# A change to a kernel

A Trainium2 kernel in raw Bass. Each change is traced through the code before it is run; then its result is given, and at the end why.

## The kernel

This version passes the check below. Parts that the changes do not touch are left out, as marked.

~~~python
import concourse.bass as bass
from concourse import mybir
from contextlib import ExitStack
def build_gps_block(nc, io, out):
    f32, i32 = mybir.dt.float32, mybir.dt.int32
    ALU, ACT, AX = mybir.AluOpType, mybir.ActivationFunctionType, mybir.AxisListType
    P = 128
    N, D = io["x"].shape
    E = io["src"].shape[0]
    L = io["L0_gnn_W1"].shape[0]
    NE, _, F = io["L0_ffn_W1"].shape
    HD = D // 8
    EPS = 1e-5
    KD = D // P
    KF = F // P
    NT = -(-N // P)
    LAST = N - (NT - 1) * P
    CUT = [(0, 512), (512, 512), (1024, N - 1024)]
    TILES_OF_CUT = [range(0, 4), range(4, 8), range(8, NT)]
    U = 4
    CE = U * P
    NC = -(-E // CE)
    FULL = E // CE
    TAIL = E - FULL * CE
    assert NC == FULL + 1 and 0 < TAIL <= P and FULL % 3 == 0
    ITER = FULL // 3
    WIN = 32
    NW = -(-N // WIN)
    AW = N + WIN + 2
    FAR = 4000.0
    BIG = 8000.0
    SPANS = [(2 * j, 2) for j in range(NT)] + [(2 * NT + j, 1) for j in range(ITER - 2 * NT)]
    PIECES = len(SPANS)
    OUT_TILES = [range(j * NT // (PIECES - NT), (j + 1) * NT // (PIECES - NT)) for j in range(PIECES - NT)]
    def rows(t):
        return LAST if t == NT - 1 else P
    with ExitStack() as ctx:
        def sb(name, shape, dt=f32):
            return ctx.enter_context(nc.sbuf_tensor(name, shape, dt))
        def sem(name):
            return ctx.enter_context(nc.semaphore(name))
        table = nc.dram_tensor("x_table", [N, D], f32).ap()
# ... lines 43 to 47 left out
        ew1 = ring[:, 0:NE * KD * F].rearrange("p (e k f) -> p e k f", e=NE, k=KD)
        onehot = sb("onehot", [P, (FULL * U + 1) * WIN])
        oh = onehot[:, :].rearrange("p (t j) -> p t j", j=WIN)
        ew2 = onehot[:, 0:NE * KF * D].rearrange("p (e k f) -> p e k f", e=NE, k=KF)
        aggT = sb("aggT", [P, KD, AW])
# ... lines 53 to 64 left out
        mix = sb("mix", [P, NT, D])
        edge_rows = mix[0:NC, 0:7, :]
        relT = mix[:, 8, 0:NC * U].rearrange("p (c u) -> p c u", u=U)
        we_bc = sb("we_bc", [P, D])
# ... lines 69 to 84 left out
        ident = sb("ident", [P, P])
        iota_i = sb("iota_i", [P, WIN], i32)
        iota = sb("iota", [P, WIN])
        ones = sb("ones", [P, P])
        pad_i = sb("pad_i", [P, 1], i32)
# ... lines 90 to 99 left out
        ksum = sb("ksum", [P, KD])
        f_oh = sb("f_oh", [P, U, WIN])
        f_rem = sb("f_rem", [P, U])
        ws = sb("ws", [P, KD, NE])
# ... lines 104 to 106 left out
        ps = [ctx.enter_context(nc.psum_tensor(f"ps{i}", [P, 512], f32)) for i in range(8)]
# ... lines 108 to 140 left out
        got = [sem(f"got{k}") for k in range(3)]
        summed = sem("summed")
        relu_done = sem("relu_done")
        window_done = sem("window_done")
# ... lines 145 to 149 left out
        slow_oh = sem("slow_oh")
        slow_win = sem("slow_win")
        slow_add = sem("slow_add")
        slow_go = sem("slow_go")
        stats_ready = sem("stats_ready")
# ... lines 155 to 159 left out
        kv_taken = sem("kv_taken")
        kvblk_ready = sem("kvblk_ready")
        nd_done = sem("nd_done")
        att_ready = sem("att_ready")
        proj_done = sem("proj_done")
        mix_done = sem("mix_done")
        mm1_done = sem("mm1_done")
        shift_ready = sem("shift_ready")
        z_ready = sem("z_ready")
        mm2_done = sem("mm2_done")
        x_ready = sem("x_ready")
        rowT = sem("rowT")
        staged = sem("staged")
        x2_ready = sem("x2_ready")
        lnT = sem("lnT")
        lnT_out = sem("lnT_out")
        logits_done = sem("logits_done")
        l_exp_in = sem("l_exp_in")
        l_exp = sem("l_exp")
        gate_ready = sem("gate_ready")
        gateT_done = sem("gateT_done")
        gateT_out = sem("gateT_out")
        gb_done = sem("gb_done")
        gb_taken = sem("gb_taken")
        h_done = sem("h_done")
        h_ready = sem("h_ready")
        y_done = sem("y_done")
        y_taken = sem("y_taken")
        block = ctx.enter_context(nc.Block())
        NPAR = L * KD
        @block.sync
        def _(sp):
            sp.wait_ge(pads_ready, 1)
            sp.dma_start(xrow[:, 0:NT - 1, :], io["x"][0:(NT - 1) * P, :].rearrange("(t p) d -> p t d", p=P)).then_inc(x_loaded, 16)
            sp.dma_start(xrow[0:LAST, NT - 1, :], io["x"][(NT - 1) * P:N, :]).then_inc(x_loaded, 16)
            sp.wait_ge(pads_ready, 4)
            for j, name in ((0, "src"), (1, "dst"), (2, "edge_weight1")):
                flat = io[name] if name != "edge_weight1" else io[name].rearrange("e a -> (e a)")
                dst = edge_rows[:, j, :] if name == "edge_weight1" else edge_rows[:, j, :].bitcast(i32)
                sp.dma_start(dst[0:FULL, :], flat[0:FULL * CE].rearrange("(c e) -> c e", e=CE)).then_inc(edges_loaded, 16)
                sp.dma_start(dst[FULL:NC, 0:TAIL], flat[FULL * CE:E].rearrange("(c e) -> c e", c=1)).then_inc(edges_loaded, 16)
            for a, name in enumerate(("b1", "gamma", "beta", "b2")):
                sp.dma_start(params_row[a * NPAR:(a + 1) * NPAR, :],
                             io["L0_gnn_" + name].rearrange("l (c p) -> (l c) p", p=P)).then_inc(small_loaded, 16)
            sp.dma_start(params_row[4 * NPAR:, :], io["L0_ffn_b1"].rearrange("e (c p) -> (e c) p", p=P)).then_inc(small_loaded, 16)
            sp.dma_start(eps_bc[:, :], io["L0_gnn_eps"].rearrange("(a l) -> a l", a=1).to_broadcast([P, L])).then_inc(small_loaded, 16)
            sp.dma_start(be_bc[:, :], io["L0_gnn_be"][0:1, :].to_broadcast([P, D])).then_inc(be_loaded, 16)
            sp.dma_start(we_bc[:, :], io["L0_gnn_We"][0, :, :].to_broadcast([P, D])).then_inc(we_loaded, 16)
            sp.dma_start(wq, io["L0_mix_Wq"].rearrange("(k p) n -> p k n", p=P)).then_inc(mixw_loaded, 16)
            sp.dma_start(wk, io["L0_mix_Wk"].rearrange("(k p) n -> p k n", p=P)).then_inc(mixw_loaded, 16)
            sp.dma_start(wv[:, :, :], io["L0_mix_Wv"].rearrange("(k p) n -> p k n", p=P)).then_inc(mixw_loaded, 16)
            sp.dma_start(qkbias[:, 0:D], io["L0_mix_bq"].rearrange("(a n) -> a n", a=1)).then_inc(mixw_loaded, 16)
            sp.dma_start(qkbias[:, D:], io["L0_mix_bk"].rearrange("(a n) -> a n", a=1)).then_inc(mixw_loaded, 16)
            sp.dma_start(bv_bc, io["L0_mix_bv"].rearrange("(a n) -> a n", a=1).to_broadcast([P, D])).then_inc(mixw_loaded, 16)
            for t in range(NT):
                sp.wait_ge(xp_ready, t + 1)
                sp.dma_start(table[t * P:t * P + rows(t), :], xplus[0:rows(t), t, :]).then_inc(table_stored[t % 2], 16)
            sp.dma_start(bp_bc[:, :], io["L0_mix_bp"].rearrange("(a n) -> a n", a=1).to_broadcast([P, D])).then_inc(bp_loaded, 16)
            sp.wait_ge(qkv_done, 3 * NT)
            sp.dma_start(wp, io["L0_mix_Wp"].rearrange("(k p) n -> p k n", p=P)).then_inc(wp_loaded, 16)
            sp.dma_start(w2[:, :, :], io["L0_gnn_W2"][0].rearrange("(k p) n -> p k n", p=P)).then_inc(w2_loaded, 16)
            for t in range(NT):
                if t == 0:
                    sp.wait_ge(kvblk_ready, 1)
                else:
                    sp.wait_ge(mix_done, t)
                sp.dma_start(xtile[0:rows(t), :], io["x"][t * P:t * P + rows(t), :]).then_inc(xtile_loaded, 16)
            sp.wait_ge(mix_done, NT)
            sp.dma_start(w1[:, :, :], io["L0_gnn_W1"][0].rearrange("(k p) n -> p k n", p=P)).then_inc(w1_loaded, 16)
            with sp.Fori(1, L) as l:
                sp.wait_ge(summed, l * NC)
                sp.dma_start(we_bc[:, :], io["L0_gnn_We"].rearrange("l a d -> (l a) d")[bass.ds(l, 1), :].to_broadcast([P, D])).then_inc(we_loaded, 16)
                sp.dma_start(be_bc[:, :], io["L0_gnn_be"][bass.ds(l, 1), :].to_broadcast([P, D])).then_inc(be_loaded, 16)
                sp.wait_ge(mm1_done, l * 4)
                sp.dma_start(w1[:, :, :], io["L0_gnn_W1"].rearrange("l (k p) n -> p (l k) n", p=P)[:, bass.ds(l * KD, KD), :]).then_inc(w1_loaded, 16)
                sp.wait_ge(mm2_done, l * 12)
                sp.dma_start(w2[:, :, :], io["L0_gnn_W2"].rearrange("l (k p) n -> p (l k) n", p=P)[:, bass.ds(l * KD, KD), :]).then_inc(w2_loaded, 16)
                for t in range(NT):
                    sp.wait_ge(staged, (l - 1) * NT + t + 1)
                    sp.dma_start(table[t * P:t * P + rows(t), :], stage[0:rows(t), t % 2, :]).then_inc(table_stored[t % 2], 16)
            sp.wait_ge(mm1_done, (L - 1) * 4 + 1)
            for e in range(NE):
                sp.dma_start(ew1[:, e, :, :], io["L0_ffn_W1"][e].rearrange("(k p) f -> p k f", p=P)).then_inc(ffn_loaded, 16)
                sp.dma_start(ew2[:, e, :, :], io["L0_ffn_W2"][e].rearrange("(k p) f -> p k f", p=P)).then_inc(ffn_loaded, 16)
            sp.dma_start(b2rows, io["L0_ffn_b2"]).then_inc(b2_loaded, 16)
            sp.dma_start(ws[:, :, :], io["L0_ffn_Ws"].rearrange("(k p) e -> p k e", p=P)).then_inc(b2_loaded, 16)
            sp.dma_start(bs_bc[:, :], io["L0_ffn_bs"].rearrange("(a e) -> a e", a=1).to_broadcast([P, NE])).then_inc(b2_loaded, 16)
            for t in range(NT):
                sp.wait_ge(y_taken, (NE - 1) * NT + t + 1)
                sp.dma_start(out[t * P:t * P + rows(t), :], mix[0:rows(t), t, :]).then_inc(out_stored, 16)
            sp.wait_ge(out_stored, NT * 16)
        @block.gpsimd
        def _(gp):
            gp.memset(xrow[:, NT - 1, :], 0.0).then_inc(pads_ready, 1)
            gp.memset(edge_rows[:, 0, :], 0.0).then_inc(pads_ready, 1)
            gp.memset(edge_rows[:, 1, :].bitcast(i32), int(FAR)).then_inc(pads_ready, 1)
            gp.memset(edge_rows[:, 2, :], 0.0).then_inc(pads_ready, 1)
            gp.memset(ident[:, :], 0.0).then_inc(iota_made, 1)
            gp.memset(ones[:, :], 1.0).then_inc(iota_made, 1)
            gp.iota(iota_i[:, :], [[1, WIN]], base=0, channel_multiplier=0).then_inc(iota_made, 1)
            gp.wait_ge(iota_made, 3)
            gp.affine_select(out=ident[:, :], in_=ident[:, :], compare_op=ALU.not_equal, fill=1.0, base=0,
                             pattern=[[-1, P]], channel_multiplier=1).then_inc(ident_ready, 1)
            def gather(k, u, done):
                gp.indirect_dma_start(out=gathered[:, k, u, :], out_offset=None, in_=table[:, :],
                                      in_offset=bass.IndirectOffsetOnAxis(ap=idx_slot[:, k, u:u + 1], axis=0)
                                      ).then_inc(done, 16)
            def messages(l):
                for b in range(2):
                    gp.wait_ge(table_stored[b], (l + 1) * (NT // 2) * 16)
                gp.wait_ge(idx_ready, l * NC + 3)
                gp.sem_inc(gather_go)
                with gp.Fori(0, ITER) as i:
                    for k in range(3):
                        gp.wait_ge(idx_ready, l * NC + i * 3 + k + 1)
                        gp.sem_inc(gather_go)
                        for u in range(U):
                            gather(k, u, got[k])
                gp.wait_ge(idx_ready, l * NC + FULL + 1)
                gp.sem_inc(gather_go)
                gather(0, 0, got[0])
                left = gp.value_load(left_i[0:1, 0:1], min_val=0, max_val=1)
                with gp.If(left > 0):
                    with gp.Fori(0, NC) as c:
                        gp.wait_ge(slow_idx, l * NC + c + 1)
                        gp.sem_inc(gather_go)
                        for u in range(U):
                            gather(0, u, slow_got)
            gp.wait_ge(prep_done, 1)
            gp.wait_ge(prepT, NT)
            gp.sem_inc(gather_go)
            messages(0)
            with gp.Fori(1, L) as l:
                messages(l)
        @block.vector
        def _(v):
            n = [0]
            def step(ins):
                ins.then_inc(dve, 1)
                n[0] += 1
                v.wait_ge(dve, n[0])
            def root_of_var(mvv, cnt, s):
                step(v.tensor_scalar(sc[:, 0, 0:cnt], mvv, EPS, None, ALU.add))
                v.sem_inc(root_in)
                v.wait_ge(act_root, s)
                step(v.reciprocal(sc[:, 2, 0:cnt], sc[:, 1, 0:cnt]))
                step(v.tensor_tensor(sc[:, 4, 0:cnt], sc[:, 0, 0:cnt], sc[:, 2, 0:cnt], ALU.mult))
                step(v.tensor_tensor(sc[:, 5, 0:cnt], sc[:, 4, 0:cnt], sc[:, 2, 0:cnt], ALU.mult))
                step(v.tensor_scalar(sc[:, 6, 0:cnt], sc[:, 5, 0:cnt], -0.5, 1.5, ALU.mult, ALU.add))
                step(v.tensor_tensor(sc[:, 3, 0:cnt], sc[:, 2, 0:cnt], sc[:, 6, 0:cnt], ALU.mult))
            v.wait_ge(x_loaded, 32)
            for t in range(NT):
                step(v.bn_stats(stats[:, t, :], xrow[:, t, :]))
                step(v.bn_aggr(mv[:, t, :], stats[:, t, :]))
            root_of_var(mv[:, :, 1], NT, 1)
            v.wait_ge(be_loaded, 16)
            for t in range(NT):
                ins = v.tensor_scalar(xrow[:, t, :], xrow[:, t, :], mv[:, t, 0:1], sc[:, 3, t:t + 1], ALU.subtract, ALU.mult)
                ins.then_inc(ln_ready, 1)
                v.wait_ge(ln_ready, t + 1)
                v.tensor_tensor(xplus[:, t, :], xrow[:, t, :], be_bc[:, :], ALU.add).then_inc(xp_ready, 1)
            v.wait_ge(edges_loaded, 96)
            step(v.tensor_copy(edge_rows[:, 3, :], edge_rows[:, 0, :].bitcast(i32)))
            step(v.tensor_copy(edge_rows[:, 4, :], edge_rows[:, 1, :].bitcast(i32)))
            step(v.tensor_reduce(edge_sc[:, 0:1], edge_rows[:, 4, :], AX.X, ALU.min))
            step(v.tensor_scalar(edge_rows[:, 5, :], edge_rows[:, 4, :], edge_sc[:, 0:1], None, ALU.subtract))
            step(v.tensor_scalar(edge_rows[:, 6, :], edge_rows[:, 5, :], float(WIN), BIG, ALU.is_lt, ALU.mult))
            step(v.tensor_tensor(edge_rows[:, 6, :], edge_rows[:, 6, :], edge_rows[:, 4, :], ALU.add))
            step(v.tensor_reduce(edge_sc[:, 1:2], edge_rows[:, 6, :], AX.X, ALU.min))
            v.sem_inc(edges_ready)
            v.wait_ge(iota_made, 3)
            step(v.tensor_copy(iota[:, :], iota_i[:, :]))
            def chunked(m):
                return ps[m][:, 0:U * NC].rearrange("p (u c) -> p c u", u=U)
            v.wait_ge(edgeT, 4)
            step(v.tensor_copy(idxT[:, 0:NC, :], chunked(0)))
            step(v.tensor_copy(idxT[:, NC:NC + 2, :], idxT[:, 1:3, :]))
            v.sem_inc(idxT_ready)
            step(v.tensor_copy(wT[:, :, :], chunked(1)))
            step(v.tensor_copy(relT, chunked(2)))
            step(v.tensor_copy(remT[:, :, :], chunked(3)))
            v.wait_ge(edgeT, 5)
            step(v.tensor_copy(base_i[:, :], ps[4][0:1, 0:NC]))
            step(v.tensor_copy(left_f[:, 0:NC], ps[4][0:1, P:P + NC]))
            step(v.tensor_reduce(left_f[:, NC:NC + 1], left_f[:, 0:NC], AX.X, ALU.min))
            step(v.tensor_scalar(left_i[:, :], left_f[:, NC:NC + 1], FAR, None, ALU.is_lt))
            step(v.tensor_copy(params[:, :], ps[5][:, 0:4 * NPAR + NE * KF]))
            nt1 = FULL * U + 1
            rel = mix[:, 8, 0:nt1].unsqueeze(2).to_broadcast([P, nt1, WIN])
            step(v.tensor_tensor(oh, iota[:, :].unsqueeze(1).to_broadcast([P, nt1, WIN]), rel, ALU.is_equal))
            v.wait_ge(small_loaded, 96)
            step(v.tensor_scalar(eps1[:, :], eps_bc[:, :], 1.0, None, ALU.add))
            step(v.memset(aggT[:, :, N:AW], 0.0))
            v.wait_ge(xnT_ready, NT)
            for k in range(KD):
                step(v.tensor_scalar(aggT[:, k, 0:N], xT[:, k, :], eps1[:, 0:1], None, ALU.mult))
            v.sem_inc(flushed)
            v.sem_inc(flushed)
            v.sem_inc(flushed)
            v.sem_inc(prep_done)
            prep_steps = n[0]
            def add_edges(l, k, c, uses, first, tiles=U):
                v.wait_ge(got[k], uses)
                for u in range(tiles):
                    ins = v.scalar_tensor_tensor(out=gathered[:, k, u, :], in0=we_bc[:, :], scalar=wT[:, bass.ds(c, 1), u:u + 1].rearrange("p a b -> p (a b)"),
                                                 in1=gathered[:, k, u, :], op0=ALU.mult, op1=ALU.add)
                ins.then_inc(summed, 1)
            def flush(l, k, c):
                base = v.value_load(base_i[0:1, bass.ds(c, 1)], min_val=0, max_val=N - 1)
                v.wait_ge(window_done, l * NC + c + 4)
                v.wait_ge(flushed, l * (NC + 1) + 3 + c)
                at = aggT[:, :, bass.ds(base, WIN)]
                v.tensor_tensor(at, ps[k][:, 0:KD * WIN].rearrange("p (a b) -> p a b", a=KD), at, ALU.add).then_inc(flushed, 1)
            GOT0 = ITER * U * 16 + 16
            GOT = ITER * U * 16
            def piece(l, lo, count):
                with v.Fori(lo, lo + count) as i:
                    for k in range(3):
                        c = i * 3 + k
                        add_edges(l, k, c, l * (GOT0 if k == 0 else GOT) + i * (U * 16) + U * 16, 0)
                        flush(l, (k + 1) % 3, c - 2)
            def messages(l, beside):
                v.wait_ge(we_loaded, l * 16 + 16)
                add_edges(l, 0, 0, l * GOT0 + U * 16, 0)
                add_edges(l, 1, 1, l * GOT + U * 16, 0)
                add_edges(l, 2, 2, l * GOT + U * 16, 0)
                flush(l, 0, 0)
                if beside:
                    for j, (lo, count) in enumerate(SPANS):
                        if j >= NT:
                            beside(j)
                        first = 1 if j == 0 else 0
                        piece(l, lo + first, count - first)
                        if j < NT:
                            beside(j)
                else:
                    piece(l, 1, ITER - 1)
                add_edges(l, 0, FULL, (l + 1) * GOT0, 0, tiles=1)
                for c in range(FULL - 2, NC):
                    flush(l, c % 3, c)
            def general(l):
                left = v.value_load(left_i[0:1, 0:1], min_val=0, max_val=1)
                with v.If(left > 0):
                    with v.Fori(0, NC) as c:
                        v.wait_ge(slow_got, (l * NC + c + 1) * U * 16)
                        for u in range(U):
                            ins = v.scalar_tensor_tensor(out=gathered[:, 0, u, :], in0=we_bc[:, :], scalar=wT[:, bass.ds(c, 1), u:u + 1].rearrange("p a b -> p (a b)"),
                                                         in1=gathered[:, 0, u, :], op0=ALU.mult, op1=ALU.add)
                        ins.then_inc(slow_sum, 1)
                        v.tensor_copy(f_rem[:, :], remT[:, bass.ds(c, 1), :].rearrange("p a u -> p (a u)")).then_inc(slow_add, 1)
                        with v.Fori(0, NW) as w:
                            done = (l * NC + c) * (2 * NW + 1) + w * 2
                            v.wait_ge(slow_add, done + 1)
                            v.tensor_tensor(f_oh[:, :, :], iota[:, :].unsqueeze(1).to_broadcast([P, U, WIN]),
                                            f_rem[:, :].unsqueeze(2).to_broadcast([P, U, WIN]), ALU.is_equal).then_inc(slow_oh, 1)
                            v.wait_ge(slow_oh, (l * NC + c) * NW + w + 1)
                            v.tensor_scalar(f_rem[:, :], f_rem[:, :], float(WIN), None, ALU.subtract).then_inc(slow_add, 1)
                            v.wait_ge(slow_win, (l * NC + c) * NW + w + 1)
                            at = aggT[:, :, bass.ds(w * WIN, WIN)]
                            v.tensor_tensor(at, ps[0][:, 0:KD * WIN].rearrange("p (a b) -> p a b", a=KD), at, ALU.add).then_inc(slow_add, 1)
            def batch_norm(l, base):
                n0 = [0]
                def bstep(ins):
                    ins.then_inc(dve, 1)
                    n0[0] += 1
                    v.wait_ge(dve, base + n0[0])
                bstep(v.tensor_copy(cur[:, :, :], par[:, :, bass.ds(l * KD, KD)]))
                for fo in range(KD):
                    v.wait_ge(mm1_done, l * 4 + fo + 1)
                    for s, (a, w) in enumerate(CUT):
                        bstep(v.bn_stats(stats[:, s, :], ps[2 + 3 * (fo % 2) + s][:, 0:w]))
                    v.sem_inc(stats_ready)
                    bstep(v.bn_aggr(mv[:, fo, :], stats[:, 0:3, :]))
                    bstep(v.tensor_scalar(sc[:, 0, 0:1], mv[:, fo, 1:2], EPS, None, ALU.add))
                    v.sem_inc(root_in)
                    bstep(v.tensor_tensor(sc[:, 7, fo:fo + 1], mv[:, fo, 0:1], cur[:, 0, fo:fo + 1], ALU.add))
                    bstep(v.tensor_tensor(sc[:, 7, fo:fo + 1], cur[:, 0, fo:fo + 1], sc[:, 7, fo:fo + 1], ALU.subtract))
                    v.wait_ge(act_root, l * 4 + fo + 2)
                    bstep(v.reciprocal(sc[:, 2, 0:1], sc[:, 1, 0:1]))
                    bstep(v.scalar_tensor_tensor(out=sc[:, 5, 0:1], in0=sc[:, 0, 0:1], scalar=sc[:, 2, 0:1], in1=sc[:, 2, 0:1], op0=ALU.mult, op1=ALU.mult))
                    bstep(v.tensor_scalar(sc[:, 6, 0:1], sc[:, 5, 0:1], -0.5, 1.5, ALU.mult, ALU.add))
                    bstep(v.scalar_tensor_tensor(out=sc[:, 3, fo:fo + 1], in0=sc[:, 2, 0:1], scalar=sc[:, 6, 0:1], in1=cur[:, 1, fo:fo + 1], op0=ALU.mult, op1=ALU.mult))
                    bstep(v.scalar_tensor_tensor(out=sc[:, 4, fo:fo + 1], in0=sc[:, 7, fo:fo + 1], scalar=sc[:, 3, fo:fo + 1], in1=cur[:, 2, fo:fo + 1], op0=ALU.mult, op1=ALU.add))
                    v.sem_inc(shift_ready)
                return n0[0]
            def attention(j):
                if j < NT:
                    r = rows(j)
                    for m, (bank, shape, dst) in enumerate(((3, None, None), (4, None, None))):
                        v.wait_ge(qkv_done, 3 * j + m + 1)
                        pr = P if m == 0 else r
                        src = ps[bank][0:pr, :]
                        if m == 0 and r < P:
                            src = src.rearrange("p (c n) -> p c n", n=P)[:, :, 0:r]
                        tmp = mixtmp[0:pr, 0, :]
                        o = mix[0:pr, j, :] if m == 0 else mixtmp[0:pr, 1, :]
                        if m == 0 and r < P:
                            tmp = tmp.rearrange("p (c n) -> p c n", n=P)[:, :, 0:r]
                            o = o.rearrange("p (c n) -> p c n", n=P)[:, :, 0:r]
                        if m == 1 and j > 0:
                            v.wait_ge(kv_done, j)
                        v.tensor_scalar(tmp, src, 0.0, None, ALU.min).then_inc(mix_t, 1)
                        v.wait_ge(mix_exp, 2 * j + m + 1)
                        step(v.scalar_tensor_tensor(out=o, in0=src, scalar=0.0, in1=tmp, op0=ALU.max, op1=ALU.add))
                    v.wait_ge(qkv_done, 3 * j + 3)
                    step(v.tensor_tensor(mixtmp[0:r, 2, :], ps[5][0:r, :], bv_bc[0:r, :], ALU.add))
                    v.sem_inc(mix_kv_in)
                    v.wait_ge(kv_done, j + 1)
                    kvp = ps[6][:, :].rearrange("p (a e) -> p a e", e=P)
                    if j == 0:
                        step(v.tensor_copy(kvacc, kvp))
                        step(v.tensor_copy(ksum[:, :], ps[7][:, 0:KD]))
                    else:
                        step(v.tensor_tensor(kvacc, kvp, kvacc, ALU.add))
                        step(v.tensor_tensor(ksum[:, :], ps[7][:, 0:KD], ksum[:, :], ALU.add))
                    v.sem_inc(kv_taken)
                    if j == NT - 1:
                        step(v.memset(kvblk[:, :], 0.0))
                        step(v.memset(ksblk[:, :], 0.0))
                        for h in range(2):
                            q = slice(h * HD, (h + 1) * HD)
                            step(v.tensor_copy(kvblk[q, :].rearrange("p (a e) -> p a e", e=P)[:, :, q], kvacc[q, :, q]))
                            for a in range(KD):
                                step(v.tensor_scalar(ksblk[q, a * P + h * HD:a * P + (h + 1) * HD], ones[q, 0:HD], ksum[q, a:a + 1], None, ALU.mult))
                        v.sem_inc(kvblk_ready)
                else:
                    for t in OUT_TILES[j - NT]:
                        r = rows(t)
                        num, den = ps[3], ps[4]
                        cols = lambda ap: ap.rearrange("p (c n) -> p c n", n=P)[:, :, 0:r]
                        v.wait_ge(nd_done, t + 1)
                        step(v.reciprocal(cols(mixtmp[:, 3, :]), cols(den[:, :])))
                        step(v.tensor_tensor(cols(mix[:, t, :]), cols(num[:, :]), cols(mixtmp[:, 3, :]), ALU.mult))
                        v.sem_inc(att_ready)
                        v.wait_ge(proj_done, t + 1)
                        if t == 0:
                            v.wait_ge(bp_loaded, 16)
                        step(v.tensor_tensor(mix[0:r, t, :], ps[5][0:r, :], bp_bc[0:r, :], ALU.add))
                        v.wait_ge(xtile_loaded, 16 * (t + 1))
                        step(v.tensor_tensor(mix[0:r, t, :], mix[0:r, t, :], xtile[0:r, :], ALU.add))
                        v.sem_inc(mix_done)
            def stage_rows(l):
                v.wait_ge(be_loaded, l * 16 + 16)
                for t in range(NT):
                    r = rows(t)
                    v.wait_ge(rowT, (l - 1) * NT + t + 1)
                    v.wait_ge(table_stored[t % 2], (l * (NT // 2) + t // 2) * 16)
                    v.tensor_tensor(stage[0:r, t % 2, :], ps[t % 2][0:r, :], be_bc[0:r, :], ALU.add).then_inc(staged, 1)
                for k in range(KD):
                    ins = v.tensor_scalar(aggT[:, k, 0:N], xT[:, k, :], eps1[:, bass.ds(l, 1)], None, ALU.mult)
                    ins.then_inc(flushed, 1) if k == KD - 1 else None
            messages(0, attention)
# ... lines 512 to 528 left out
            for t in range(NT):
                r = rows(t)
                if t >= 2:
                    v.wait_ge(lnT, t - 1)
                v.tensor_scalar(stage[0:r, t % 2, :], mix[0:r, t, :], mv[0:r, t, 0:1], sc[0:r, 3, t:t + 1], ALU.subtract, ALU.mult).then_inc(staged, 1)
            v.wait_ge(b2_loaded, 48)
            v.wait_ge(logits_done, NT)
# ... lines 536 to 542 left out
            step(v.tensor_tensor(lgt(0), lgt(0), col(0), ALU.subtract))
            v.sem_inc(l_exp_in)
            v.wait_ge(l_exp, 1)
            step(v.tensor_reduce(sc[:, 1, :], lgt(1), AX.X, ALU.add))
            step(v.reciprocal(sc[:, 2, :], sc[:, 1, :]))
            step(v.tensor_tensor(lgt(1), lgt(1), col(2), ALU.mult))
            step(v.tensor_reduce(sc[:, 3, :], lgt(1), AX.X, ALU.max))
            step(v.tensor_tensor(lgt(2), lgt(1), col(3), ALU.is_equal))
            step(v.tensor_scalar(sc[:, 4, 0:NE], iota[:, 0:NE], -1.0, float(NE), ALU.mult, ALU.add))
            step(v.tensor_tensor(lgt(2), lgt(2), sc[:, 4, 0:NE].unsqueeze(1).to_broadcast([P, NT, NE]), ALU.mult))
            step(v.tensor_reduce(sc[:, 5, :], lgt(2), AX.X, ALU.max))
            step(v.tensor_tensor(lgt(2), lgt(2), col(5), ALU.is_equal))
            step(v.tensor_tensor(lgt(3), lgt(2), col(3), ALU.mult))
            v.sem_inc(gate_ready)
            for t in range(NT):
                r = rows(t)
# ... lines 559 to 564 left out
            for e in range(NE):
                for t in range(NT):
# ... lines 567 to 572 left out
                    v.scalar_tensor_tensor(out=mix[0:r, t, :], in0=ps[t % 2][0:r, :], scalar=lg[0:r, 3, t, e:e + 1],
                                           in1=mix[0:r, t, :], op0=ALU.mult, op1=ALU.add).then_inc(y_taken, 1)
        @block.scalar
        def _(a):
            def root(s, src, dst):
                a.wait_ge(root_in, s)
                a.activation(dst, src, ACT.Sqrt).then_inc(act_root, 1)
# ... lines 580 to 587 left out
            def relu(l, k, c, tiles=U):
                a.wait_ge(summed, l * NC + c + 1)
                a.wait_ge(window_done, l * NC + c + 1)
                a.activation(message[:, k, 0:tiles, :], gathered[:, k, 0:tiles, :], ACT.Relu).then_inc(relu_done, 1)
            def piece(l, lo, count):
                with a.Fori(lo, lo + count) as i:
                    for k in range(3):
                        relu(l, k, i * 3 + k)
                        a.wait_ge(relu_done, l * NC + i * 3 + k + 1)
                        a.activation(idx_slot[:, k, :], idxT[:, bass.ds(i * 3 + k + 3, 1), :].rearrange("p a u -> p (a u)"), ACT.Copy).then_inc(idx_ready, 1)
            def last_chunk(l):
                relu(l, 0, FULL, tiles=1)
                a.wait_ge(relu_done, l * NC + NC)
                a.activation(idx_slot[:, 0, :], idxT[:, 0, :], ACT.Copy).then_inc(idx_ready, 1)
            def general(l):
                left = a.value_load(left_i[0:1, 0:1], min_val=0, max_val=1)
                with a.If(left > 0):
                    with a.Fori(0, NC) as c:
                        a.wait_ge(idx_ready, l * NC + NC + 3)
                        a.activation(idx_slot[:, 0, :], idxT[:, bass.ds(c, 1), :].rearrange("p a u -> p (a u)"), ACT.Copy).then_inc(slow_idx, 1)
                        a.wait_ge(slow_sum, l * NC + c + 1)
                        a.activation(message[:, 0, :, :], gathered[:, 0, :, :], ACT.Relu).then_inc(slow_relu, 1)
                        a.wait_ge(slow_win, (l * NC + c + 1) * NW)
                    a.activation(idx_slot[:, 0, :], idxT[:, 0, :], ACT.Copy)
            def dense(l):
                for fo in range(KD):
                    root(l * 4 + fo + 2, sc[:, 0, 0:1], sc[:, 1, 0:1])
                    a.wait_ge(shift_ready, l * 4 + fo + 1)
                    for s, (lo, w) in enumerate(CUT):
                        a.activation(zT[:, fo, lo:lo + w], ps[2 + 3 * (fo % 2) + s][:, 0:w], ACT.Relu,
                                     bias=sc[:, 4, fo:fo + 1], scale=sc[:, 3, fo:fo + 1]).then_inc(z_ready, 1)
                for s, (lo, w) in enumerate(CUT):
                    for fo in range(KD):
                        g = s * KD + fo
                        a.wait_ge(mm2_done, l * 12 + g + 1)
                        a.activation(xT[:, fo, lo:lo + w], ps[2 + g % 6][:, 0:w], ACT.Relu, bias=cur[:, 3, fo:fo + 1]).then_inc(x_ready, 1)
# ... lines 624 to 637 left out
            with a.Fori(1, L) as l:
                piece(l, 0, ITER)
                last_chunk(l)
                general(l)
                dense(l)
            root(L * 4 + 2, sc[:, 0, :], sc[:, 1, :])
            for t in range(NT):
                r = rows(t)
                a.wait_ge(lnT, t + 1)
                a.activation(zT[:, :, t * P:t * P + r], ps[2 + t % 2][:, :].rearrange("p (c n) -> p c n", n=P)[:, :, 0:r], ACT.Copy).then_inc(lnT_out, 1)
            a.wait_ge(l_exp_in, 1)
            a.activation(lg[:, 1, :, :], lg[:, 0, :, :], ACT.Exp).then_inc(l_exp, 1)
            for e in range(NE):
                if e >= 2:
                    a.wait_ge(y_done, (e - 1) * NT)
                for f in range(KF):
                    for s, (lo, w) in enumerate(CUT):
                        a.wait_ge(h_done, e * 6 + f * 3 + s + 1)
                        a.activation(hT[e % 2][:, f, lo:lo + w], ps[2 + f * 3 + s][:, 0:w], ACT.Gelu,
                                     bias=params[:, 4 * NPAR + e * KF + f:4 * NPAR + e * KF + f + 1]).then_inc(h_ready, 1)
        @block.tensor
        def _(pe):
            def mm(o, lhsT, rhs, start, stop):
                return nc.tensor.matmul(o, lhsT, rhs, start=start, stop=stop)
            for _ in range(3):
                pe.sem_inc(window_done)
            pe.wait_ge(ident_ready, 1)
            for t in range(NT):
                r = rows(t)
                pe.wait_ge(ln_ready, t + 1)
                if t >= 2:
                    pe.wait_ge(xnT_ready, t - 1)
                for c in range(KD):
                    ins = pe.transpose(ps[6 + t % 2][:, c * P:c * P + r], xrow[0:r, t, c * P:(c + 1) * P], ident[0:r, 0:r])
                ins.then_inc(prepT, 1)
            pe.wait_ge(edges_ready, 1)
            for m, row in enumerate((3, 2, 5, 6)):
                for u in range(U):
                    ins = pe.transpose(ps[m][:, u * NC:(u + 1) * NC], edge_rows[:, row, u * P:(u + 1) * P], ident[0:NC, 0:NC])
                ins.then_inc(edgeT, 1)
            pe.transpose(ps[4][0:1, 0:NC], edge_sc[:, 0:1], ident[0:NC, 0:NC])
            pe.transpose(ps[4][0:1, P:P + NC], edge_sc[:, 1:2], ident[0:NC, 0:NC])
            pe.wait_ge(small_loaded, 96)
            npar = 4 * NPAR + NE * KF
            pe.transpose(ps[5][:, 0:npar], params_row[:, :], ident[0:npar, 0:npar]).then_inc(edgeT, 1)
            pe.wait_ge(prep_done, 1)
            def windows(l, k, c, tiles=U):
                pe.wait_ge(relu_done, l * NC + c + 1)
                pe.wait_ge(flushed, l * (NC + 1) + c + 1)
                for q in range(KD):
                    for u in range(tiles):
                        ins = mm(ps[k][:, q * WIN:(q + 1) * WIN], message[:, k, u, q * P:(q + 1) * P],
                                 oh[:, bass.ds(c * U + u, 1), :].rearrange("p a j -> p (a j)"), u == 0, u == tiles - 1)
                ins.then_inc(window_done, 1)
            def piece(l, lo, count):
                with pe.Fori(lo, lo + count) as i:
                    for k in range(3):
                        windows(l, k, i * 3 + k)
            def general(l):
                left = pe.value_load(left_i[0:1, 0:1], min_val=0, max_val=1)
                with pe.If(left > 0):
                    with pe.Fori(0, NC) as c:
                        pe.wait_ge(slow_relu, l * NC + c + 1)
                        pe.sem_inc(slow_go)
                        with pe.Fori(0, NW) as w:
                            pe.wait_ge(slow_oh, (l * NC + c) * NW + w + 1)
                            for q in range(KD):
                                for u in range(U):
                                    ins = mm(ps[0][:, q * WIN:(q + 1) * WIN], message[:, 0, u, q * P:(q + 1) * P], f_oh[:, u, :], u == 0, u == U - 1)
                            ins.then_inc(slow_win, 1)
                    pe.wait_ge(slow_add, (l + 1) * NC * (2 * NW + 1))
            def attention(j):
                if j < NT:
                    r = rows(j)
                    cols = slice(j * P, j * P + r)
                    if j == 0:
                        pe.wait_ge(mixw_loaded, 96)
                    if j > 0:
                        pe.wait_ge(mix_kv_in, j)
                    for c in range(KD):
                        for k in range(KD):
                            mm(ps[3][:, c * P:c * P + r], wq[:, k, c * P:(c + 1) * P], xT[:, k, cols], k == 0, False)
                        ins = mm(ps[3][:, c * P:c * P + r], qkbias[:, c * P:(c + 1) * P], ones[0:1, 0:r], False, True)
                    ins.then_inc(qkv_done, 1)
                    for k in range(KD):
                        mm(ps[4][0:r, :], xT[:, k, cols], wk[:, k, :], k == 0, False)
                    mm(ps[4][0:r, :], ones[0:1, 0:r], qkbias[:, D:], False, True).then_inc(qkv_done, 1)
                    for k in range(KD):
                        ins = mm(ps[5][0:r, :], xT[:, k, cols], wv[:, k, :], k == 0, k == KD - 1)
                    ins.then_inc(qkv_done, 1)
                else:
                    if j == NT:
                        pe.wait_ge(kvblk_ready, 1)
                        pe.wait_ge(wp_loaded, 16)
                    for t in OUT_TILES[j - NT]:
                        r = rows(t)
                        if t > 0:
                            pe.wait_ge(mix_done, t)
                        for bank, blk in ((3, kvblk), (4, ksblk)):
                            for c in range(KD):
                                ins = mm(ps[bank][:, c * P:c * P + r], blk[:, c * P:(c + 1) * P], mix[:, t, c * P:c * P + r], True, True)
                        ins.then_inc(nd_done, 1)
                        pe.wait_ge(att_ready, t + 1)
                        for k in range(KD):
                            ins = mm(ps[5][0:r, :], mix[:, t, k * P:k * P + r], wp[:, k, :], k == 0, k == KD - 1)
                        ins.then_inc(proj_done, 1)
            def key_value(j):
                r = rows(j)
                pe.wait_ge(mix_kv_in, j + 1)
                if j > 0:
                    pe.wait_ge(kv_taken, j)
                for c in range(KD):
                    mm(ps[6][:, c * P:(c + 1) * P], mixtmp[0:r, 1, c * P:(c + 1) * P], mixtmp[0:r, 2, c * P:(c + 1) * P], True, True)
                    ins = mm(ps[7][:, c:c + 1], mixtmp[0:r, 1, c * P:(c + 1) * P], ones[0:r, 0:1], True, True)
                ins.then_inc(kv_done, 1)
            def dense(l):
                pe.wait_ge(flushed, (l + 1) * (NC + 1) + 2)
                pe.wait_ge(w1_loaded, l * 16 + 16)
                for fo in range(KD):
                    if fo >= 2:
                        pe.wait_ge(z_ready, l * 12 + 3 * (fo - 1))
                    for k in range(KD):
                        for s, (lo, w) in enumerate(CUT):
                            ins = mm(ps[2 + 3 * (fo % 2) + s][:, 0:w], w1[:, k, fo * P:(fo + 1) * P], aggT[:, k, lo:lo + w], k == 0, k == KD - 1)
                    ins.then_inc(mm1_done, 1)
                pe.wait_ge(z_ready, (l + 1) * 12)
                pe.wait_ge(w2_loaded, l * 16 + 16)
                for s, (lo, w) in enumerate(CUT):
                    for fo in range(KD):
                        g = s * KD + fo
                        if g >= 6:
                            pe.wait_ge(x_ready, l * 12 + g - 5)
                        for k in range(KD):
                            ins = mm(ps[2 + g % 6][:, 0:w], w2[:, k, fo * P:(fo + 1) * P], zT[:, k, lo:lo + w], k == 0, k == KD - 1)
                        ins.then_inc(mm2_done, 1)
                    if s > 0:
                        rows_of(l, s - 1)
                rows_of(l, len(CUT) - 1)
            def rows_of(l, s):
                pe.wait_ge(x_ready, l * 12 + (s + 1) * KD)
                for t in TILES_OF_CUT[s]:
                    r = rows(t)
                    if t >= 2:
                        free_rows(l, t)
                    for c in range(KD):
                        ins = pe.transpose(ps[t % 2][0:r, c * P:(c + 1) * P], xT[:, c, t * P:t * P + r], ident[:, :])
                    ins.then_inc(rowT, 1)
            def free_rows(l, t):
                if last[0]:
                    pe.wait_ge(x2_ready, t - 1)
                else:
                    pe.wait_ge(staged, l * NT + t - 1)
# ... lines 790 to 823 left out
            def hidden(e):
                for f in range(KF):
                    for s, (lo, w) in enumerate(CUT):
                        if e > 0:
                            pe.wait_ge(h_ready, (e - 1) * 6 + f * 3 + s + 1)
                    for k in range(KD):
                        for s, (lo, w) in enumerate(CUT):
                            ins = mm(ps[2 + f * 3 + s][:, 0:w], ew1[:, e, k, f * P:(f + 1) * P], zT[:, k, lo:lo + w], k == 0, k == KD - 1)
                            if k == KD - 1:
                                ins.then_inc(h_done, 1)
# ... lines 834 to 862 left out
def kernel(**inputs):
# ... lines 864 to 869 left out
    for name in inputs:
        a = _np.ascontiguousarray(inputs[name])
        arrays[f"in_{name}"] = a
        io[name] = nc.dram_tensor(f"in_{name}", a.shape, _mybir.dt.from_np(a.dtype), kind="ExternalInput").ap()
    shape = inputs["x"].shape
    out = nc.dram_tensor("out_0", shape, _mybir.dt.float32, kind="ExternalOutput").ap()
# ... lines 876 to 879 left out
~~~

## The check

Each version is built for the chip and then run in the instruction-level simulator with its race detector on. The run must end, and the outputs must be finite and agree with the reference within bounds. A version can fail by a data race, a semaphore race, a deadlock, NaN or inf, wrong values, a read of memory that it has not written, or a refusal by the build. The simulator fills memory that was never written with NaN and refuses most reads of bytes that still belong to an earlier tile. The race detector takes semaphore waits and drains, with what follows from them, as order. Queue order serves between TensorE's matmuls and transposes, except in the row-tile case below; on another engine it does not order a compute instruction's write after an earlier compute instruction's read, whatever the distance. It also counts as data races, when nothing orders them, two engines on one PSUM bank and 32-partition quadrant, reads included; two matmuls from different row tiles of one tiling mode into one bank and quadrant; and two Pool instructions in which different Q7 cores both read or both write the same 16 partitions, the cores being counted from each operand's start partition. A wait on an engine's compute instruction covers its earlier compute instructions. Most reads of SBUF or PSUM bytes last written under another tensor's name are refused, padding included.

## Change 1, to the kernel above

~~~diff
--- before.py
+++ after.py
@@ -227,10 +227,9 @@
             sp.wait_ge(mix_done, NT)
             sp.dma_start(w1[:, :, :], io["L0_gnn_W1"][0].rearrange("(k p) n -> p k n", p=P)).then_inc(w1_loaded, 16)
             with sp.Fori(1, L) as l:
-                sp.wait_ge(summed, l * NC)
+                sp.wait_ge(mm1_done, l * KD)
                 sp.dma_start(we_bc[:, :], io["L0_gnn_We"].rearrange("l a d -> (l a) d")[bass.ds(l, 1), :].to_broadcast([P, D])).then_inc(we_loaded, 16)
                 sp.dma_start(be_bc[:, :], io["L0_gnn_be"][bass.ds(l, 1), :].to_broadcast([P, D])).then_inc(be_loaded, 16)
-                sp.wait_ge(mm1_done, l * 4)
                 sp.dma_start(w1[:, :, :], io["L0_gnn_W1"].rearrange("l (k p) n -> p (l k) n", p=P)[:, bass.ds(l * KD, KD), :]).then_inc(w1_loaded, 16)
                 sp.wait_ge(mm2_done, l * 12)
                 sp.dma_start(w2[:, :, :], io["L0_gnn_W2"].rearrange("l (k p) n -> p (l k) n", p=P)[:, bass.ds(l * KD, KD), :]).then_inc(w2_loaded, 16)
@@ -323,7 +322,7 @@
             step(v.tensor_copy(edge_rows[:, 4, :], edge_rows[:, 1, :].bitcast(i32)))
             step(v.tensor_reduce(edge_sc[:, 0:1], edge_rows[:, 4, :], AX.X, ALU.min))
             step(v.tensor_scalar(edge_rows[:, 5, :], edge_rows[:, 4, :], edge_sc[:, 0:1], None, ALU.subtract))
-            step(v.tensor_scalar(edge_rows[:, 6, :], edge_rows[:, 5, :], float(WIN), BIG, ALU.is_lt, ALU.mult))
+            step(v.tensor_scalar(edge_rows[:, 6, :], edge_rows[:, 5, :], 16.0, BIG, ALU.is_lt, ALU.mult))
             step(v.tensor_tensor(edge_rows[:, 6, :], edge_rows[:, 6, :], edge_rows[:, 4, :], ALU.add))
             step(v.tensor_reduce(edge_sc[:, 1:2], edge_rows[:, 6, :], AX.X, ALU.min))
             v.sem_inc(edges_ready)
@@ -347,6 +346,7 @@
             nt1 = FULL * U + 1
             rel = mix[:, 8, 0:nt1].unsqueeze(2).to_broadcast([P, nt1, WIN])
             step(v.tensor_tensor(oh, iota[:, :].unsqueeze(1).to_broadcast([P, nt1, WIN]), rel, ALU.is_equal))
+            step(v.memset(oh[:, :, 16:32], 0.0))
             v.wait_ge(small_loaded, 96)
             step(v.tensor_scalar(eps1[:, :], eps_bc[:, :], 1.0, None, ALU.add))
             step(v.memset(aggT[:, :, N:AW], 0.0))
~~~

### Trace

1. The hunks:
 - Sync loop over layers: `sp.wait_ge(summed, l * NC)` becomes `sp.wait_ge(mm1_done, l * KD)`, and the later `mm1_done, l * 4` wait goes. This touches `we_bc`, `be_bc` and `w1`.
 - `edge_rows[:, 6, :]`: the threshold falls from 32 to 16. This reaches `edge_sc[:, 1:2]`, `left_i` and `remT`.
 - A new `memset` zeroes columns 16..31 of `oh`, inside a `step`.

2. Sync hunk: is `KD` 4? `dense` raises `mm1_done` KD times per layer and everything else counts `l * 4`, so KD=4. At l=1 the wait is for 4, the last mm1 of layer 0. Does that cover the `we_bc` readers? `dense` first waits `flushed, (l + 1) * (NC + 1) + 2`. Each flush follows `window_done`, which follows `relu_done`, which follows `summed`. So every `add_edges` is covered. The slow loop also reads `we_bc`; PE passes `slow_add, (l + 1) * NC * (2 * NW + 1)` before `dense`. Closed, and stronger than before.

3. Can the later loads starve anything? mm1 of layer l-1 needs only `w1_loaded, (l-1)*16+16`, issued earlier. `we_loaded` and the new `be_loaded` are needed only by `stage_rows(l)` and `messages(l)`, later. The old `be_bc` reads are covered by earlier `staged` or `xp_ready` waits. No cycle.

4. Memset: `oh` is written by a `step` that is waited, then the memset is waited too. PE starts windows after `prep_done`, which comes later. The view is strided fp32 in SBUF on VectorE, and legal. Window columns 16..31 now add zeros.

5. Are edges at offsets 16..31 lost? Row 6 is dst + 8000 for offset < 16, otherwise dst. `remT` holds dst for the excluded ones, and the slow loop matches it over all `NW` windows. Arithmetic is consistent: no double count. Padding dst is 4000, and `left_f < FAR` is false for 4000, so padding does not raise `left_i`.

6. Does the slow path now run? It runs if any 512-edge chunk spans an offset of 16 or more. NT is even by the `table_stored` counts, and `mix[:, 8]` and the cuts give NT=10, so N ≤ 1280. `OUT_TILES` needs ITER > 20, so FULL ≥ 63 and E > 32256, at least 25 edges per node. At 25 to 32 a chunk averages 16 to 20 nodes, so left=1 for irregular degrees. Only a high degree, or a perfectly regular one of 32, keeps left=0. The inputs are not printed, so this is likely, not certain.

7. Slow path, ACT and Pool, c=0: `idx_slot[:, 0]` is written after `idx_ready, l*NC+NC+3`; its last gather ended before `summed`. Gathers wait `slow_idx`; DVE waits 64 on `slow_got`; ACT waits `slow_sum`. `message[:, 0]` is free because DVE flushed chunk FULL first. At c=1 ACT has waited `slow_win` for NW. Closed.

8. PSUM `ps[0]`: PE at w+1 waits `slow_oh`, issued after DVE waits `slow_add, done + 1`, which covers the previous add. Closed.

9. `f_rem`: within one c, `slow_oh` guards the read by the compare, and `slow_add` guards the next compare. Across c: at w=NW-1 DVE issues `v.tensor_scalar(f_rem[:, :], f_rem[:, :], float(WIN), None, ALU.subtract).then_inc(slow_add, 1)`, waits `slow_win`, and issues the aggT add. At c+1 it waits `slow_got`, issues four `scalar_tensor_tensor`, then `v.tensor_copy(f_rem[:, :], remT...)`. Which wait covers that subtract?
 - `slow_win` comes from PE, which waited only `slow_oh`, raised before the subtract.
 - `slow_got` comes from Pool after `slow_idx`, which ACT raises after `slow_win`; no subtract in that chain.
 - `slow_add` is next waited after the copy.
 So nothing orders the copy's write after the subtract's read and write of `f_rem`. The check does not count queue order on DVE for a write after a read at any distance; the Trainium skill's VectorE page likewise says the DRAIN is no data-visibility fence. This is a data race at the c=0 to c=1 turn of layer 0.

10. The rest: `f_oh` at c+1 follows `slow_add` base+1, fine. The slow loop also costs NC·NW windows per layer, long but finite; the race comes far earlier.

11. Weighing: the sync hunk and one-hot hunk hold, and the arithmetic stays right. The narrowed threshold probably sends the run into the slow loop, whose `f_rem` reload is unordered. Forecast: a data race, unless the hidden graph keeps each chunk within 16 nodes, in which case it passes.

Verdict before the run: it fails with a data race (chance of passing: 30 in 100).

### Result

The version failed with a data race.

~~~text
RaceCondition: Single-core race (core 0)
WRITE(f_rem) without proper synchronization with prior op WRITE(f_rem) which is DVE instruction #710, but this WRITE is only synchronized with DVE instructions through #709.
Prior Instruction I-3170 : DVE TensorScalarPtr wait:S[slow_oh]>=R[DVE_tmp_3167] out=[dt.float32@f_rem_set:[[4, 128], [1, 4]]] in=[dt.float32@f_rem_set:[[4, 128], [1, 4]], 32] op0=AluOpType.subtract reverse0=False op1=AluOpType.bypass reverse1=False apply_transpose=False is_tensor_scalar_addr=False is_scalar_tensor_tensor=False is_tensor_tensor_scan=False negate_second_output=False  update:S[slow_add]++1
Current Instruction I-3145 : DVE TensorCopy out=[dt.float32@f_rem_set:[[4, 128], [1, 4]]] in=[dt.float32@remT_set:R[DVE_tmp_3146][[316, 128], [1, 4]]]  update:S[slow_add]++1
~~~

## Trying a fix

Step 9 found this: I-3145 is the `tensor_copy` reloading `f_rem`, I-3170 the subtract, DVE #710. Order through #709 fits the preceding compare, carried by `slow_oh` and `slow_win`. A repair must wait for all earlier `slow_add` increments, `2 * NW + 1` per chunk, before the copy.

~~~diff
--- before.py
+++ after.py
@@ -407,4 +407,5 @@
                                                          in1=gathered[:, 0, u, :], op0=ALU.mult, op1=ALU.add)
                         ins.then_inc(slow_sum, 1)
+                        v.wait_ge(slow_add, (l * NC + c) * (2 * NW + 1))
                         v.tensor_copy(f_rem[:, :], remT[:, bass.ds(c, 1), :].rearrange("p a u -> p (a u)")).then_inc(slow_add, 1)
                         with v.Fori(0, NW) as w:
~~~

Each chunk raises `slow_add` once for the copy and twice per window, so the new wait covers the last subtract and add. At the first chunk it asks for 0, and later only for increments already issued on VectorE, so it cannot deadlock. The other slow-loop buffers look ordered through `slow_win`, `slow_sum` and `slow_add`. A fault later in the slow loop or in the next layer may still have been hidden, but a pass is likely. Chance of passing: 80 in 100.

The patched version passed the check.

The run confirms that the race reported on `f_rem` is closed and that no second fault stops this run; the patched version was not run on a chip. The new wait is a real order, so the patch cures the fault. The try says that a repair must wait for all earlier `slow_add` increments, but the fault needs only the reload ordered after the subtract. The wait also counts the last `aggT` add, for which the first compare of the chunk waits in any case, by `v.wait_ge(slow_add, done + 1)`. The change stays whole; its sync hunk was not tested alone.

## Why change 1 failed

The message names two writes of `f_rem`, the subtract and the reload. The check takes waits and drains, with what follows from them, as order; VectorE's queue does not serve, so the reload must be ordered after the subtract. The same lines stood in the first kernel, which passed, so `left` was 0 there and the loop was skipped. The threshold of 16 leaves the edges at offsets 16 to 31 to the loop, so `left` became 1 and the loop ran.

On a chip the Trainium skill reports stale same-engine reads that one intervening DVE op removes. Here the add and four `scalar_tensor_tensor` lie between, so likely only the checker objects.

The trace in hindsight. Step 9 decided it and holds on the order. Step 6 made the slow loop likely but rested on unprinted inputs; the result settles that it ran.

In step 6 the lines it names do not by themselves give NT=10: the third cut holds up to 512 columns, so NT=12, with N up to 1536, would fit them too. The message's `remT` stride of 316 gives NC=79, so FULL=78 and ITER=26, which admits both. The ratio of at least 25 edges per node survives: FULL=78 means at least 39937 edges, which over 1536 nodes is 26 per node.

Step 9's DRAIN citation omits that one intervening DVE op removed the stale read.

To carry over. When a change alters a condition that guards a rarely taken branch, trace that branch's second trip: a scratch tile that a compute instruction reloads at the head of each trip must be ordered after its last reads and writes in the previous trip, by a wait, a drain or what follows from them. Under this check the queue of an engine other than TensorE does not give that order between compute instructions.
